# A change to a kernel

A Trainium2 kernel in Tile for eight cores. Each change is traced through the code before it is run; then its result is given, and at the end why.

## The inputs

From the reference program:

~~~python
kernel_name = 'mk_xattn_seq_d2_seqx_r8_d16588'
~~~

The reference program's inputs, by name, type and shape, before any split over the cores:

~~~text
x: bfloat16 [8, 100, 128]
ctx_1024: bfloat16 [8, 1444, 128]
L0_xattn_wq: bfloat16 [128, 1024]
L0_xattn_wk: bfloat16 [128, 1024]
L0_xattn_wv: bfloat16 [128, 1024]
L0_xattn_wo: bfloat16 [1024, 128]
L0_xattn_norm_w: bfloat16 [128]
~~~

## The kernel

This version passes the check below.

~~~python
from concourse import bass, mybir
from concourse.masks import make_identity
BF = mybir.dt.bfloat16
F32 = mybir.dt.float32
ALU = mybir.AluOpType
ACT = mybir.ActivationFunctionType
AX = mybir.AxisListType
ET = mybir.EngineType
NQ, D, NH = 100, 128, 16
NKV = 1444
NT = 12
KT = [122, 122] + [120] * 10
OFF = [sum(KT[:t]) for t in range(NT)]
KW = [128 if t % 4 < 3 and t != 1 or t == NT - 1 else KT[t] for t in range(NT)]
HEADS = [0, 2, 1, 3, *range(4, NH, 2), *range(5, NH, 2)]
GROUPS = [(0, 4), (4, 4), (8, 4), (12, 3)]
LAST = len(GROUPS) - 1
BLOCKS = [(0, 4), (4, 8), (8, 10), (10, 12)]
SHIFT2 = 30.0
def input_shard_spec():
    b = ("core_a", "core_b", "hbm")
    return {
        "x": (b, None, None), "ctx_1024": (b, None, None), "L0_xattn_wv": (None, b), "L0_xattn_wo": (b, None),
    }
def kernel(tc, ins, outs):
    with tc.manual_schedule(engines={ET.PE, ET.Activation, ET.DVE, ET.SP, ET.Pool}):
        body(tc, ins, outs)
def body(tc, ins, outs):
    nc = tc.nc
    x, ctx = ins["x"], ins["ctx_1024"]
    wq, wk, wv, wo = (ins["L0_xattn_" + k] for k in ("wq", "wk", "wv", "wo"))
    nw = ins["L0_xattn_norm_w"]
    out = outs[0]
    v, s, g, pe, sy = nc.vector, nc.scalar, nc.gpsimd, nc.tensor, nc.sync
    with tc.sbuf_pool(name="sb", bufs=1) as sb, tc.sbuf_pool(name="pp", bufs=20) as pp, tc.sbuf_pool(
        name="pl", bufs=2
    ) as pl, tc.psum_pool(name="ps", bufs=4) as ps, tc.psum_pool(name="pc", bufs=2) as pc, tc.psum_pool(
        name="pm", bufs=2
    ) as pm:
        x_sb = sb.tile([NQ, D], BF, name="x_sb")
        nw_sb = sb.tile([D, 1], BF, name="nw_sb")
        wq_sb = sb.tile([D, 256], BF, name="wq_sb")
        wk_sb = sb.tile([D, 256], BF, name="wk_sb")
        wq_my = sb.tile([D, 128], BF, name="wq_my")
        wk_my = sb.tile([D, 128], BF, name="wk_my")
        wv_sb = sb.tile([D, 128], BF, name="wv_sb")
        wo_sb = sb.tile([128, D], BF, name="wo_sb")
        cn = sb.tile([122, NT, D], BF, name="cn")
        c_main = ctx[0, 0:1440, :].rearrange("(p t) d -> p t d", t=NT)
        c_rest = ctx[0, 1440:1444, :].rearrange("(p t) d -> p t d", t=2)
        sy.dma_start(out=x_sb[:], in_=x[0, :, :])
        g.dma_start(out=nw_sb[:], in_=nw[:].unsqueeze(1))
        sy.dma_start(out=wk_sb[:], in_=wk[:, 0:256])
        sy.dma_start(out=wq_sb[:], in_=wq[:, 0:256])
        sy.dma_start(out=cn[0:120, 0:4, :], in_=c_main[:, 0:4, :])
        sy.dma_start(out=cn[120:122, 0:2, :], in_=c_rest)
        sy.dma_start(out=cn[0:120, 4:NT, :], in_=c_main[:, 4:NT, :])
        ones = sb.tile([128, 128], BF, name="ones")
        v.memset(ones[:], 1.0)
        ident = sb.tile([128, 128], BF, name="ident")
        make_identity(nc, ident[:])
        pid = g.partition_id()
        g.dma_start(out=wq_my[:], in_=wq[:, bass.ds(pid * 128, 128)])
        g.dma_start(out=wk_my[:], in_=wk[:, bass.ds(pid * 128, 128)])
        g.dma_start(out=wv_sb[:], in_=wv[:, :])
        g.dma_start(out=wo_sb[:], in_=wo[:, :])
        eps = sb.tile([128, 1], F32, name="eps")
        v.memset(eps[:], 1e-6)
        tiny = sb.tile([128, 2], F32, name="tiny")
        s.preload_act_table_set("natural_log_exp_and_others")
        qT = sb.tile([128, 2, NQ], BF, name="qT")
        cT = sb.tile([D, NKV + 8], BF, name="cT")
        v.memset(cT[:, NKV : NKV + 8], 0.0)
        rl_all = sb.tile([128, 17], F32, name="rl_all")
        v.memset(rl_all[:], 1.0)
        mine = sb.tile([NQ, D], BF, name="mine")
        identf = sb.tile([128, 128], F32, name="identf")
        g.tensor_copy(identf[:], ident[:])
        def warm(n, w=128):
            d = pc.tile([128, 512], F32, name="c")
            for _ in range(n):
                pe.matmul(d[:, 0:w], lhsT=ones[:, 0:128], rhs=ones[:, 0:w], start=True, stop=True)
        def warm2(n):
            d = pc.tile([128, 512], F32, name="c")
            for _ in range(n):
                pe.matmul(d[:, 0:128], lhsT=ones[:, 0:128], rhs=ones[:, 0:128], start=True, stop=True)
        wqT = sb.tile([128, 2, D], BF, name="wqT")
        wvT = sb.tile([128, 2, D], BF, name="wvT")
        v.memset(wqT[:], 0.0)
        v.memset(wvT[:], 0.0)
        wkT = sb.tile([128, 2, D], BF, name="wkT")
        wkT_my = sb.tile([128, D], BF, name="wkT_my")
        ma_my = sb.tile([128, D], BF, name="ma_my")
        ma = sb.tile([128, 8, D], BF, name="ma")
        mx_my = sb.tile([128, 3 * D], BF, name="mx_my")
        mx = sb.tile([128, 8, 3 * D], BF, name="mx")
        def share(dst, src):
            with tc.collective(replica_groups=[list(range(8))], shared_outs=[dst[:]], sems=1) as cc:
                (recv,) = cc.sems
                cc.remote_dma_broadcast_einops(dst[:], src[:], remote_sem=recv, repeat="R p f -> S p R f")
                cc.wait_inc(recv, 16, acquire=[dst[:]])
        def transpose(pool, tag, src, evacs, k=128):
            t_ps = pool.tile([128, 1024], BF, name=tag)
            pe.transpose(t_ps[:, 0:k], src, ident[0:k, 0:k])
            for f in evacs:
                f(t_ps)
        xsq = sb.tile([NQ, D], F32, name="xsq")
        st = sb.tile([NQ, 4], F32, name="st")
        dg = sb.tile([NQ, 2, NQ], BF, name="dg")
        rb = sb.tile([128, 1, NQ], F32, name="rb")
        xT = sb.tile([D, NQ], BF, name="xT")
        xnT = sb.tile([D, NQ], BF, name="xnT")
        qk = sb.tile([D, NH * NQ], BF, name="qk")
        ctp = {}
        def ctx_evac(b, eng):
            o, w = OFF[b * 4], sum(KT[b * 4 : b * 4 + 4])
            eng(cT[:, o : o + w], ctp[b][:, 0:w])
        def ctx_transpose(b, eng):
            t_ps = pm.tile([128, 1024], BF, name="m")
            o = OFF[b * 4]
            for t in range(b * 4, b * 4 + 4):
                k = KT[t]
                pe.transpose(t_ps[:, OFF[t] - o : OFF[t] - o + k], cn[0:k, t, :], ident[0:k, 0:k])
            ctp[b] = t_ps
            if eng:
                ctx_evac(b, eng)
        qkp = {}
        def qk_proj(p0, n):
            qkp[p0] = k_ps = pm.tile([128, 512], F32, name="m")
            for p in range(p0, p0 + n):
                h = HEADS[p]
                w = mx[:, h // 2, 0:D] if h % 2 else ma[:, h // 2, :]
                pe.matmul(k_ps[:, (p - p0) * NQ : (p - p0 + 1) * NQ], lhsT=w, rhs=xnT[:], start=True, stop=True)
        def qk_evac(p0, n, eng):
            eng(qk[:, p0 * NQ : (p0 + n) * NQ], qkp[p0][:, 0 : n * NQ])
        vcopy, scopy = v.tensor_copy, s.copy
        warm(16)
        transpose(pm, "m", x_sb[:], [lambda p: v.tensor_scalar(xT[:], p[:, 0:NQ], nw_sb[:], None, op0=ALU.mult)], NQ)
        s.activation(xsq[:], x_sb[:], ACT.Square, accum_out=st[:, 0:1])
        s.activation(st[:, 1:2], st[:, 0:1], ACT.Ln, bias=eps[0:NQ], scale=1.0 / D)
        s.activation(st[:, 2:3], st[:, 1:2], ACT.Exp, scale=-0.5)
        v.tensor_scalar(dg[:, 0, :], ident[0:NQ, 0:NQ], st[:, 2:3], None, op0=ALU.mult)
        v.scalar_tensor_tensor(
            dg[:, 1, :], ident[0:NQ, 0:NQ], st[:, 2:3], dg[:, 0, :], op0=ALU.mult, op1=ALU.subtract
        )
        warm(3)
        t_ps = pm.tile([128, 1024], BF, name="m")
        for j in range(2):
            pe.transpose(t_ps[:, j * D : (j + 1) * D], wk_sb[:, j * D : (j + 1) * D], ident[:])
        s.copy(wkT[:], t_ps[:, 0 : 2 * D].rearrange("p (j d) -> p j d", j=2))
        warm(2)
        q_ps = ps.tile([128, 512], F32, name="s")
        for j in range(2):
            pe.matmul(
                q_ps[:, j * NQ : (j + 1) * NQ], lhsT=wq_sb[:, j * D : (j + 1) * D], rhs=xT[:], start=True, stop=True
            )
        s.copy(qT[:], q_ps[:, 0 : 2 * NQ].rearrange("p (j q) -> p j q", j=2))
        warm(1)
        r_ps = ps.tile([128, 512], F32, name="s")
        pe.matmul(r_ps[:, 0:NQ], lhsT=ones[0:NQ, :], rhs=dg[:, 0, :], start=True, stop=False)
        c_ps = pm.tile([128, 1024], BF, name="m")
        def c_evac(t0, eng):
            o, w = OFF[t0], KT[t0] + KT[t0 + 1]
            eng(cT[:, o : o + w], c_ps[:, o : o + w])
        def c_part(t0, eng=None):
            for t in (t0, t0 + 1):
                pe.transpose(c_ps[:, OFF[t] : OFF[t] + KT[t]], cn[0 : KT[t], t, :], ident[0 : KT[t], 0 : KT[t]])
            if eng:
                c_evac(t0, eng)
        c_part(0)
        warm(0)
        pe.matmul(r_ps[:, 0:NQ], lhsT=ones[0:NQ, :], rhs=dg[:, 1, :], start=False, stop=True)
        s.copy(rb[:, 0, :], r_ps[:, 0:NQ])
        c_evac(0, scopy)
        k_ps = [ps.tile([128, 512], F32, name="s"), pc.tile([128, 512], F32, name="c")]
        for j in range(2):
            for a in range(2):
                h = slice(a * 64, a * 64 + 64)
                pe.matmul(k_ps[a][:, j * NQ : (j + 1) * NQ], lhsT=wkT[h, j, :], rhs=qT[h, j, :], start=True, stop=True)
        for j in range(2):
            v.tensor_tensor(
                qk[:, j * 200 : (j + 1) * 200].rearrange("p (t q) -> p t q", t=2),
                k_ps[j][:, 0:200].rearrange("p (t q) -> p t q", t=2), rb[:].to_broadcast([128, 2, NQ]), op=ALU.mult,
            )
        g.tensor_tensor(xnT[:], xT[:], rb[:, 0, :], op=ALU.mult)
        warm(3)
        def pair(lhsT, rhs):
            o_ps = pm.tile([128, 512], F32, name="m")
            for a in range(2):
                pe.matmul(o_ps[:, a * D : (a + 1) * D], lhsT=lhsT[:, a, :], rhs=rhs[:], start=True, stop=True)
            return o_ps
        def by_head(dst):
            return [
                lambda p: v.tensor_copy(dst[0:64, 0, :], p[0:64, 0:128]),
                lambda p: v.tensor_copy(dst[64:128, 1, :], p[64:128, 0:128]),
            ]
        def m_a():
            transpose(pc, "c", wq_my[:], by_head(wqT))
        def m_b():
            transpose(pc, "c", wk_my[:], [lambda p: v.tensor_copy(wkT_my[:], p[:, 0:128])])
        def m_c():
            o_ps = pair(wqT, wkT_my)
            v.tensor_copy(ma_my[:], o_ps[:, 0:D])
            share(ma, ma_my)
            v.tensor_copy(mx_my[:, 0:D], o_ps[:, D : 2 * D])
        def wvo_a():
            transpose(pm, "m", wv_sb[:], by_head(wvT))
        def wvo_b():
            o_ps = pair(wvT, wo_sb)
            v.tensor_copy(mx_my[:, D : 3 * D], o_ps[:, 0 : 2 * D])
            share(mx, mx_my)
        def wvo(p):
            h = HEADS[p]
            return mx[:, h // 2, (1 + h % 2) * D : (2 + h % 2) * D]
        CT = sb.tile([D, NH * NQ], BF, name="CT")
        xa = sb.tile([NQ, D], F32, name="xa")
        steps = [(gi, t) for gi in range(len(GROUPS)) for t in range(NT)]
        acc, pts, lss, aps = {}, {}, {}, {}
        def score_first():
            w, k = KW[0], KT[0]
            pts[0] = pt = pp.tile([128, 400], BF, name="pt")
            for a in (0, 200):
                sp = ps.tile([128, 512], F32, name="s")
                pe.matmul(sp[0:w, 0:200], lhsT=cT[:, 0:w], rhs=qk[:, a : a + 200], start=True, stop=True)
                s.activation(pt[0:k, a : a + 200], sp[0:k, 0:200], ACT.Exp)
        def score(i):
            if i == 0:
                return score_first()
            gi, t = steps[i]
            q0, n, k = GROUPS[gi][0] * NQ, GROUPS[gi][1] * NQ, KT[t]
            sp = ps.tile([128, 512], F32, name="s")
            w = KW[t]
            pe.matmul(sp[0:w, 0:n], lhsT=cT[:, OFF[t] : OFF[t] + w], rhs=qk[:, q0 : q0 + n], start=True, stop=True)
            pt = pp.tile([128, 400], BF, name="pt")
            s.activation(pt[0:k, 0:n], sp[0:k, 0:n], ACT.Exp)
            pts[i] = pt
        def add(i):
            gi, t = steps[i]
            n, k = GROUPS[gi][1] * NQ, KT[t]
            eng = v if t % 3 or gi == LAST and t == 9 else g
            if t < 3:
                lss[gi, t] = pts[i]
            else:
                ls = lss[gi, t % 3]
                eng.tensor_tensor(ls[0:k, 0:n], ls[0:k, 0:n], pts[i][0:k, 0:n], op=ALU.add)
        def merge(gi, j):
            n, k = GROUPS[gi][1] * NQ, KT[j]
            a, b = lss[gi, 1], lss[gi, j]
            v.tensor_tensor(a[0:k, 0:n], a[0:k, 0:n], b[0:k, 0:n], op=ALU.add)
        def pv(i):
            gi, t = steps[i]
            n, k = GROUPS[gi][1] * NQ, KT[t]
            if t == 0:
                acc[gi] = pc.tile([128, 512], F32, name="c")
            pe.matmul(
                acc[gi][:, 0:n], lhsT=cn[0:k, t, :], rhs=pts[i][0:k, 0:n], start=(t == 0), stop=(t == NT - 1)
            )
        def evac(gi):
            p0, nh = GROUPS[gi]
            v.tensor_copy(CT[:, p0 * NQ : (p0 + nh) * NQ], acc[gi][:, 0 : nh * NQ])
        def l_mm(l_ps, src, k, nh, first, last):
            n = nh * NQ
            for h in range(nh):
                w = min(128, n - h * NQ)
                pe.matmul(
                    l_ps[0:w, h : h + 1], lhsT=src[0:k, h * NQ : h * NQ + w], rhs=ones[0:k, 0:1],
                    start=(first and h == 0), stop=last, skip_group_check=True,
                )
        def sums(gi):
            aps[gi, "l"] = l_ps = pm.tile([128, 512], F32, name="m")
            l_mm(l_ps, lss[gi, 1], 122, GROUPS[gi][1], True, True)
        def recip(gi):
            p0, nh = GROUPS[gi]
            v.reciprocal(rl_all[0:NQ, p0 : p0 + nh], aps[gi, "l"][0:NQ, 0:nh])
        def a_mm(gi, h0, h1):
            p0 = GROUPS[gi][0]
            aps[gi, h0] = pm.tile([128, 512], F32, name="m")
            for h in range(h0, h1):
                pe.matmul(
                    aps[gi, h0][0:NQ, (h - h0) * D : (h - h0 + 1) * D], lhsT=CT[:, (p0 + h) * NQ : (p0 + h + 1) * NQ],
                    rhs=wvo(p0 + h), start=True, stop=True,
                )
        def a_add(gi, h0, h):
            p = GROUPS[gi][0] + h
            v.scalar_tensor_tensor(
                xa[:], aps[gi, h0][0:NQ, (h - h0) * D : (h - h0 + 1) * D], rl_all[0:NQ, p : p + 1], xa[:] if p else x_sb[:],
                op0=ALU.mult, op1=ALU.add,
            )
        LAG = 3
        todo = {
            0: [lambda: c_part(2, vcopy)],
            1: [m_a, lambda: ctx_transpose(1, vcopy)],
            2: [m_b],
            4: [m_c],
            5: [lambda: ctx_transpose(2, vcopy)],
            6: [wvo_a],
            8: [wvo_b],
        }
        for gi in range(1, len(GROUPS)):
            e = gi * NT - (5 if gi > 1 else 4)
            p0 = GROUPS[gi][0]
            for p, n, ev in ((p0, 2, vcopy), (p0 + 2, 2, scopy)) if gi == 1 else ((p0, 4, scopy),):
                todo.setdefault(e, []).append(lambda p=p, n=n: qk_proj(p, n))
                todo.setdefault(e + 1, []).append(lambda p=p, n=n, ev=ev: qk_evac(p, n, ev))
        def later(i, f, *a):
            todo.setdefault(i, []).append(lambda: f(*a))
        for gi in range(LAST):
            e = (gi + 1) * NT
            a = e + 6
            later(e + 1, merge, gi, 2)
            later(e + 2, merge, gi, 0)
            for d, f in ((e + 3, evac), (e + 5, sums), (e + 6, recip)):
                later(d, f, gi)
            nh = GROUPS[gi][1]
            for h0, h1 in ((0, 3), (3, nh)) if nh > 4 else ((0, nh),):
                later(a, a_mm, gi, h0, h1)
                for h in range(h0, h1):
                    later(a + 1 + h - h0, a_add, gi, h0, h)
                a += 6
        n_steps = len(steps)
        first_adds = {i: [] for i in range(8)}
        first_adds.update({8: range(0, 5), 9: (5, 6), 10: (7, 8, 9), 11: (10,), 12: (11,)})
        for i in range(n_steps):
            score(i)
            for j in first_adds.get(i, [i - 1]):
                add(j)
            if i >= LAG:
                pv(i - LAG)
            for f in todo.get(i, []):
                f()
        p_last = sb.tile([122, NT * NQ], BF, name="p_last")
        lq = slice((NH - 1) * NQ, NH * NQ)
        def score_last(b):
            t0, t1 = BLOCKS[b]
            sp = ps.tile([128, 512], F32, name="s")
            for t in range(t0, t1):
                pe.matmul(
                    sp[:, (t - t0) * NQ : (t - t0 + 1) * NQ], lhsT=cT[:, OFF[t] : OFF[t] + 128], rhs=qk[:, lq],
                    start=True, stop=True,
                )
            s.activation(p_last[:, t0 * NQ : t1 * NQ], sp[0:122, 0 : (t1 - t0) * NQ], ACT.Exp)
        def pv_last(b):
            for t in range(*BLOCKS[b]):
                k = KT[t]
                pe.matmul(
                    acc_last[:, 0:NQ], lhsT=cn[0:k, t, :], rhs=p_last[0:k, t * NQ : (t + 1) * NQ],
                    start=(t == 0), stop=(t == NT - 1),
                )
        def l_last_mm(b):
            for t in range(*BLOCKS[b]):
                k, w = KT[t], min(128, (NT - t) * NQ)
                pe.matmul(
                    l_ps[0:w, nh : nh + 1], lhsT=p_last[0:k, t * NQ : t * NQ + w], rhs=ones[0:k, 0:1],
                    start=(t == 0), stop=False, skip_group_check=True,
                )
        p0, nh = GROUPS[LAST]
        score_last(0)
        add(n_steps - 1)
        pv(n_steps - 3)
        score_last(1)
        pv(n_steps - 2)
        score_last(2)
        pv(n_steps - 1)
        score_last(3)
        merge(LAST, 2)
        merge(LAST, 0)
        acc_last = pc.tile([128, 512], F32, name="c")
        l_ps = ps.tile([128, 512], F32, name="s")
        for b in range(len(BLOCKS)):
            pv_last(b)
            if b < 2:
                l_last_mm(b)
        l_last_mm(2)
        l_last_mm(3)
        s.copy(CT[:, p0 * NQ : (p0 + nh) * NQ], acc[LAST][:, 0 : nh * NQ])
        s.copy(CT[:, lq], acc_last[:, 0:NQ])
        l_mm(l_ps, lss[LAST, 1], 122, nh, False, True)
        a_ps = [pool.tile([128, 512], F32, name=tag) for pool, tag in ((pm, "m"), (pm, "m"), (ps, "s"))]
        def a_last(h):
            return a_ps[max(h - 1, 0)][0:NQ, (h == 1) * D : ((h == 1) + 1) * D]
        for h in range(nh + 1):
            pe.matmul(
                a_last(h), lhsT=CT[:, (p0 + h) * NQ : (p0 + h + 1) * NQ], rhs=wvo(p0 + h), start=True, stop=True
            )
        rl = rl_all[0:NQ, p0:NH]
        v.reciprocal(rl, l_ps[0:NQ, 0 : nh + 1])
        a_sb = sb.tile([NQ, nh + 1, D], BF, name="a_sb")
        v.tensor_tensor(
            a_sb[:, 0:2, :], a_ps[0][0:NQ, 0 : 2 * D].rearrange("p (h d) -> p h d", h=2),
            rl[:, 0:2].unsqueeze(2).to_broadcast([NQ, 2, D]), op=ALU.mult,
        )
        for h in (2, 3):
            s.mul(a_sb[:, h, :], a_last(h), rl[:, h : h + 1])
        xp_ps = ps.tile([128, 512], F32, name="s")
        pe.matmul(xp_ps[:, 0:NQ], lhsT=xa[:], rhs=identf[0:NQ, 0:NQ], start=True, stop=False)
        warm2(5)
        for h in (2, 0, 1, 3):
            pe.matmul(xp_ps[:, 0:NQ], lhsT=a_sb[:, h, :], rhs=ident[0:NQ, 0:NQ], start=False, stop=(h == nh))
        warm2(4)
        xpT = sb.tile([D, NQ], BF, name="xpT")
        s.copy(xpT[:], xp_ps[:, 0:NQ])
        blocks = [(0, 2), (2, 6), (6, 10), (10, 12)]
        s2 = [ps.tile([128, 512], F32, name="s") for _ in blocks]
        for sp, (t0, t1) in zip(s2, blocks):
            for t in range(t0, t1):
                pe.matmul(
                    sp[:, (t - t0) * NQ : (t - t0 + 1) * NQ], lhsT=cT[:, OFF[t] : OFF[t] + 128], rhs=xpT[:],
                    start=True, stop=True,
                )
        for h in (3, 0, 1, 2):
            v.scalar_tensor_tensor(xa[:], a_last(h), rl[:, h : h + 1], xa[:], op0=ALU.mult, op1=ALU.add)
        p2 = sb.tile([122, NT, NQ], BF, name="p2")
        for sp, (t0, t1) in zip(s2, blocks):
            s.activation(
                p2[:, t0:t1, :], sp[0:122, 0 : (t1 - t0) * NQ].rearrange("p (t q) -> p t q", q=NQ), ACT.Exp,
                bias=-SHIFT2,
            )
        c2 = pc.tile([128, 512], F32, name="c")
        l2 = pm.tile([128, 512], F32, name="m")
        for t0, t1 in blocks:
            for t in range(t0, t1):
                k = KT[t]
                pe.matmul(l2[0:NQ, 0:1], lhsT=p2[0:k, t, :], rhs=ones[0:k, 0:1], start=(t == 0), stop=(t == NT - 1))
            for t in range(t0, t1):
                k = KT[t]
                pe.matmul(c2[0:NQ, 0:D], lhsT=p2[0:k, t, :], rhs=cn[0:k, t, :], start=(t == 0), stop=(t == NT - 1))
        rl2 = rl_all[0:NQ, NH : NH + 1]
        v.reciprocal(rl2, l2[0:NQ, 0:1])
        v.scalar_tensor_tensor(mine[:], c2[0:NQ, 0:D], rl2, xa[:], op0=ALU.mult, op1=ALU.add)
        okt = sb.tile([128, 2, NH + 1], F32, name="okt")
        cnt = sb.tile([128, 1], BF, name="cnt")
        fl = sb.tile([1, 1], F32, name="fl")
        v.tensor_scalar(okt[:, 0, :], rl_all[:], 1e-30, None, op0=ALU.is_gt)
        v.scalar_tensor_tensor(
            okt[:, 1, :], rl_all[:], 1e26, okt[:, 0, :], op0=ALU.is_lt, op1=ALU.mult, accum_out=cnt[:]
        )
        f_ps = pm.tile([128, 512], F32, name="m")
        pe.matmul(f_ps[0:1, 0:1], lhsT=cnt[:], rhs=ones[:, 0:1], start=True, stop=True)
        v.tensor_scalar(fl[:], f_ps[0:1, 0:1], 128.0 * (NH + 1) - 0.5, None, op0=ALU.is_gt)
        H = NQ // 2
        every = sb.tile([H, 8, 2 * D], BF, name="every")
        fe = sb.tile([1, 8, 1], F32, name="fe")
        ov = out[:, :, :].rearrange("r (p t) d -> p r (t d)", t=2)
        parts = [(0, 18), (18, H)]
        with tc.collective(replica_groups=[list(range(8))], shared_outs=[every[:], fe[:]], sems=3) as cc:
            for (a, b), sem in zip(parts, cc.sems):
                cc.remote_dma_broadcast_einops(
                    every[a:b], mine[2 * a : 2 * b, :], remote_sem=sem, repeat="R (p t) f -> S p R (t f)", sizes={"t": 2}
                )
            cc.remote_dma_broadcast_einops(fe[:], fl[:], remote_sem=cc.sems[2], repeat="R p f -> S p R f")
            for (a, b), sem in zip(parts, cc.sems):
                cc.wait_inc(sem, 16, acquire=[every[a:b]])
            cc.wait_inc(cc.sems[2], 16, acquire=[fe[:]])
        for a, b in parts:
            sy.dma_start(out=ov[a:b], in_=every[a:b])
        fs = sb.tile([1, 1], F32, name="fs")
        fi = sb.tile([1, 1], mybir.dt.int32, name="fi")
        v.tensor_reduce(fs[:], fe[:, :, 0], axis=AX.X, op=ALU.add)
        v.tensor_scalar(fi[:], fs[:], 7.5, None, op0=ALU.is_lt)
        bad = nc.values_load(fi[0:1, 0:1], min_val=0, max_val=1)
        def row_softmax(lhs, m, dst):
            sp = [ps.tile([128, 512], F32, name="s") for _ in range(3)]
            w = [sum(KT[b * 4 : b * 4 + 4]) for b in range(3)]
            mx = fbp.tile([128, 8], F32, name="mx")
            p = fbp.tile([128, NKV], BF, name="p")
            pT = fbp.tile([122, NT, 128], BF, name="pT")
            for b in range(3):
                o = OFF[b * 4]
                pe.matmul(sp[b][0:m, 0 : w[b]], lhsT=lhs, rhs=cT[:, o : o + w[b]], start=True, stop=True)
                v.tensor_reduce(mx[0:m, b : b + 1], sp[b][0:m, 0 : w[b]], axis=AX.X, op=ALU.max)
            v.tensor_reduce(mx[0:m, 3:4], mx[0:m, 0:3], axis=AX.X, op=ALU.max)
            v.tensor_scalar(mx[0:m, 3:4], mx[0:m, 3:4], -1.0, None, op0=ALU.mult)
            for b in range(3):
                o = OFF[b * 4]
                s.activation(
                    p[0:m, o : o + w[b]], sp[b][0:m, 0 : w[b]], ACT.Exp, bias=mx[0:m, 3:4],
                    accum_out=mx[0:m, 4 + b : 5 + b],
                )
            v.tensor_reduce(mx[0:m, 7:8], mx[0:m, 4:7], axis=AX.X, op=ALU.add)
            v.reciprocal(mx[0:m, 7:8], mx[0:m, 7:8])
            for b in range(3):
                tp = pm.tile([128, 1024], BF, name="m")
                for t in range(b * 4, b * 4 + 4):
                    o = (t % 4) * 128
                    pe.transpose(tp[0 : KT[t], o : o + m], p[0:m, OFF[t] : OFF[t] + KT[t]], ident[0:m, 0:m])
                for t in range(b * 4, b * 4 + 4):
                    o = (t % 4) * 128
                    v.tensor_copy(pT[0 : KT[t], t, 0:m], tp[0 : KT[t], o : o + m])
            c = pc.tile([128, 512], F32, name="c")
            for t in range(NT):
                k = KT[t]
                pe.matmul(c[0:m, 0:D], lhsT=pT[0:k, t, 0:m], rhs=cn[0:k, t, :], start=(t == 0), stop=(t == NT - 1))
            v.tensor_scalar(dst, c[0:m, 0:D], mx[0:m, 7:8], None, op0=ALU.mult)
        with tc.If(bad != 0):
            with tc.sbuf_pool(name="fb", bufs=2) as fbp:
                with tc.For_i(0, NH * NQ, NQ) as q0:
                    lq = fbp.tile([D, NQ], BF, name="lq")
                    v.tensor_copy(lq[:], qk[:, bass.ds(q0, NQ)])
                    cf = fbp.tile([NQ, D], BF, name="cf")
                    row_softmax(lq[:], NQ, cf[:])
                    tp = pm.tile([128, 1024], BF, name="m")
                    pe.transpose(tp[:, 0:NQ], cf[:], ident[0:NQ, 0:NQ])
                    v.tensor_copy(CT[:, bass.ds(q0, NQ)], tp[:, 0:NQ])
                aT2 = ps.tile([128, 512], F32, name="s")
                a2 = ps.tile([128, 512], F32, name="s")
                for p in range(NH):
                    cq = CT[:, p * NQ : (p + 1) * NQ]
                    pe.matmul(aT2[:, 0:NQ], lhsT=wvo(p), rhs=cq, start=(p == 0), stop=False)
                    pe.matmul(a2[0:NQ, 0:D], lhsT=cq, rhs=wvo(p), start=(p == 0), stop=(p == NH - 1))
                pe.matmul(aT2[:, 0:NQ], lhsT=x_sb[:], rhs=ident[0:NQ, 0:NQ], start=False, stop=True)
                xpT2 = fbp.tile([D, NQ], BF, name="xpT2")
                v.tensor_copy(xpT2[:], aT2[:, 0:NQ])
                xa2 = fbp.tile([NQ, D], F32, name="xa2")
                v.tensor_tensor(xa2[:], a2[0:NQ, 0:D], x_sb[:], op=ALU.add)
                c2f = fbp.tile([NQ, D], F32, name="c2f")
                row_softmax(xpT2[:], NQ, c2f[:])
                fin = fbp.tile([128, D], BF, name="fin")
                v.memset(fin[:], 0.0)
                v.tensor_tensor(fin[0:NQ, :], c2f[:], xa2[:], op=ALU.add)
                ev2 = fbp.tile([128, 8, D], BF, name="ev2")
                with tc.collective(replica_groups=[list(range(8))], shared_outs=[ev2[:]], sems=1) as cc:
                    (recv,) = cc.sems
                    cc.remote_dma_broadcast_einops(ev2[:], fin[:], remote_sem=recv, repeat="R p f -> S p R f")
                    cc.wait_inc(recv, 16, acquire=[ev2[:]])
                sy.dma_start(out=out[:, :, :].rearrange("r q d -> q r d"), in_=ev2[0:NQ, :, :])
~~~

## The check

Each version is built for the chip and then run in the instruction-level simulator with its race detector on. The run must end, and the outputs must be finite and agree with the reference within bounds. A version can fail by a data race, a semaphore race, a deadlock, NaN or inf, wrong values, a read of memory that it has not written, or a refusal by the build. The simulator fills memory that was never written with NaN and refuses most reads of bytes that still belong to an earlier tile. Tile gives a tile its slot at its first write; tiles of one tag take their slots in the order in which the code first writes them, while other ready work may be reordered; a deadlock over slots is found when the kernel is built. The race detector takes semaphore waits and drains, with what follows from them, as order. Queue order serves between TensorE's matmuls and transposes, except in the row-tile case below; on another engine it does not order a compute instruction's write after an earlier compute instruction's read, whatever the distance. It also counts as data races, when nothing orders them, two engines on one PSUM bank and 32-partition quadrant, reads included; two matmuls from different row tiles of one tiling mode into one bank and quadrant; and two Pool instructions in which different Q7 cores both read or both write the same 16 partitions, the cores being counted from each operand's start partition. A wait on an engine's compute instruction covers its earlier compute instructions. Most reads of SBUF or PSUM bytes last written under another tensor's name are refused, padding included.

## Change 1, to the kernel above

~~~diff
--- before.py
+++ after.py
@@ -46,6 +46,7 @@
         wv_sb = sb.tile([D, 128], BF, name="wv_sb")
         wo_sb = sb.tile([128, D], BF, name="wo_sb")
         cn = sb.tile([122, NT, D], BF, name="cn")
+        ca = sb.tile([122, NT, 132], BF, name="ca")
         c_main = ctx[0, 0:1440, :].rearrange("(p t) d -> p t d", t=NT)
         c_rest = ctx[0, 1440:1444, :].rearrange("(p t) d -> p t d", t=2)
         sy.dma_start(out=x_sb[:], in_=x[0, :, :])
@@ -71,6 +72,7 @@
         qT = sb.tile([128, 2, NQ], BF, name="qT")
         cT = sb.tile([D, NKV + 8], BF, name="cT")
         v.memset(cT[:, NKV : NKV + 8], 0.0)
+        v.memset(ca[:, :, D : D + 1], 1.0)
         rl_all = sb.tile([128, 17], F32, name="rl_all")
         v.memset(rl_all[:], 1.0)
         mine = sb.tile([NQ, D], BF, name="mine")
@@ -183,28 +185,27 @@
                 k_ps[j][:, 0:200].rearrange("p (t q) -> p t q", t=2), rb[:].to_broadcast([128, 2, NQ]), op=ALU.mult,
             )
         g.tensor_tensor(xnT[:], xT[:], rb[:, 0, :], op=ALU.mult)
-        warm(3)
         def pair(lhsT, rhs):
             o_ps = pm.tile([128, 512], F32, name="m")
             for a in range(2):
                 pe.matmul(o_ps[:, a * D : (a + 1) * D], lhsT=lhsT[:, a, :], rhs=rhs[:], start=True, stop=True)
             return o_ps
-        def by_head(dst):
+        def by_head(dst, eng):
             return [
-                lambda p: v.tensor_copy(dst[0:64, 0, :], p[0:64, 0:128]),
-                lambda p: v.tensor_copy(dst[64:128, 1, :], p[64:128, 0:128]),
+                lambda p: eng(dst[0:64, 0, :], p[0:64, 0:128]),
+                lambda p: eng(dst[64:128, 1, :], p[64:128, 0:128]),
             ]
         def m_a():
-            transpose(pc, "c", wq_my[:], by_head(wqT))
+            transpose(pc, "c", wq_my[:], by_head(wqT, scopy))
         def m_b():
-            transpose(pc, "c", wk_my[:], [lambda p: v.tensor_copy(wkT_my[:], p[:, 0:128])])
+            transpose(pm, "m", wk_my[:], [lambda p: v.tensor_copy(wkT_my[:], p[:, 0:128])])
         def m_c():
             o_ps = pair(wqT, wkT_my)
             v.tensor_copy(ma_my[:], o_ps[:, 0:D])
             share(ma, ma_my)
             v.tensor_copy(mx_my[:, 0:D], o_ps[:, D : 2 * D])
         def wvo_a():
-            transpose(pm, "m", wv_sb[:], by_head(wvT))
+            transpose(pm, "m", wv_sb[:], by_head(wvT, vcopy))
         def wvo_b():
             o_ps = pair(wvT, wo_sb)
             v.tensor_copy(mx_my[:, D : 3 * D], o_ps[:, 0 : 2 * D])
@@ -212,6 +213,8 @@
         def wvo(p):
             h = HEADS[p]
             return mx[:, h // 2, (1 + h % 2) * D : (2 + h % 2) * D]
+        m_a()
+        warm(1)
         CT = sb.tile([D, NH * NQ], BF, name="CT")
         xa = sb.tile([NQ, D], F32, name="xa")
         steps = [(gi, t) for gi in range(len(GROUPS)) for t in range(NT)]
@@ -288,14 +291,16 @@
             )
         LAG = 3
         todo = {
-            0: [lambda: c_part(2, vcopy)],
-            1: [m_a, lambda: ctx_transpose(1, vcopy)],
-            2: [m_b],
-            4: [m_c],
-            5: [lambda: ctx_transpose(2, vcopy)],
-            6: [wvo_a],
-            8: [wvo_b],
+            0: [lambda: c_part(2, vcopy), m_b],
+            1: [lambda: ctx_transpose(1, vcopy)],
+            2: [m_c],
+            4: [lambda: ctx_transpose(2, vcopy)],
+            5: [wvo_a],
+            6: [wvo_b],
         }
+        for c in range(4):
+            w = slice(3 * c, 3 * c + 3)
+            todo.setdefault(16 + 4 * c, []).append(lambda w=w: g.tensor_copy(ca[:, w, 0:D], cn[:, w, :]))
         for gi in range(1, len(GROUPS)):
             e = gi * NT - (5 if gi > 1 else 4)
             p0 = GROUPS[gi][0]
@@ -416,16 +421,11 @@
                 bias=-SHIFT2,
             )
         c2 = pc.tile([128, 512], F32, name="c")
-        l2 = pm.tile([128, 512], F32, name="m")
-        for t0, t1 in blocks:
-            for t in range(t0, t1):
-                k = KT[t]
-                pe.matmul(l2[0:NQ, 0:1], lhsT=p2[0:k, t, :], rhs=ones[0:k, 0:1], start=(t == 0), stop=(t == NT - 1))
-            for t in range(t0, t1):
-                k = KT[t]
-                pe.matmul(c2[0:NQ, 0:D], lhsT=p2[0:k, t, :], rhs=cn[0:k, t, :], start=(t == 0), stop=(t == NT - 1))
+        for t in range(NT):
+            k = KT[t]
+            pe.matmul(c2[0:NQ, 0:129], lhsT=p2[0:k, t, :], rhs=ca[0:k, t, 0:129], start=(t == 0), stop=(t == NT - 1))
         rl2 = rl_all[0:NQ, NH : NH + 1]
-        v.reciprocal(rl2, l2[0:NQ, 0:1])
+        v.reciprocal(rl2, c2[0:NQ, 128:129])
         v.scalar_tensor_tensor(mine[:], c2[0:NQ, 0:D], rl2, xa[:], op0=ALU.mult, op1=ALU.add)
         okt = sb.tile([128, 2, NH + 1], F32, name="okt")
         cnt = sb.tile([128, 1], BF, name="cnt")
~~~

### Trace

1. The hunks in order:
   - `ca`, a new SBUF tile [122, 12, 132] BF16 in `sb` (3168 bytes a partition).
   - `v.memset(ca[:, :, D : D + 1], 1.0)`, writing column 128 of every t.
   - `warm(3)` is removed after the `xnT` multiply. `by_head` takes an engine. `m_a` evacuates by `s.copy`. `m_b` moves from `pc`/"c" to `pm`/"m". `wvo_a` keeps DVE.
   - `m_a()` and `warm(1)` run before the steps loop.
   - `todo` moves: m_b to 0, ctx 1 stays at 1, m_c to 2, ctx 2 to 4, wvo_a to 5, wvo_b to 6.
   - Four Pool copies from `cn[:, w, :]` into `ca[:, w, 0:D]` at steps 16, 20, 24 and 28.
   - The second attention drops `l2` and accumulates 129 columns into `c2`; the reciprocal reads `c2` column 128.

2. Tag "c" (two slots). In writing order: earlier warm tiles, `k_ps[1]`, the `m_a` tile, the `warm(1)` tile, then `acc[0]`, first written by `pv(0)` at step 3. Does any tile wait on something that comes later? The `m_a` tile needs a warm tile's slot. `warm(1)` needs the slot of `k_ps[1]`, freed by the DVE multiply into `qk[:, 200:400]`, which rests only on `rb` and earlier matmuls. `acc[0]` needs one of the two slots: that of `m_a` is freed by two ScalarE copies queued ahead of the first score's Exp, and that of `warm(1)` by its own matmul. `m_a` waits for the `wq_my` DMA, which waits for nothing in the loop. No cycle is formed.

3. Tag "m" (two slots). `t_ps` of wk comes first, then `c_ps`, held until `c_evac(2)` inside `c_part(2, vcopy)` at step 0. `m_b` at step 0 takes the slot of `t_ps`, freed by the `wkT` copy. `ctx_transpose(1)` at step 1 takes the slot of `c_ps`, freed by that DVE evacuation. `m_c` at step 2 takes the slot of `m_b`, freed by `v.tensor_copy(wkT_my[:], ...)`. Then ctx 2, wvo_a and wvo_b alternate, each freed by a DVE copy, and `qk_proj(4, 2)` follows at step 8. Each release is queued ahead of the next need.

4. Data order for the moved blocks.
   - `wqT` is zeroed by `v.memset(wqT[:], 0.0)` and then half-written by ScalarE. Tile derives that cross-engine wait from the tile accesses, and `pair(wqT, wkT_my)` at step 2 follows both writers.
   - Score at t=4 reads `cT` from OFF[4]=484, written by ctx 1 at step 1. Score at t=8 reads OFF[8]=964, written by ctx 2 at step 4.
   - Score at t=2 reads columns 244 to 371, covered by t=2 and 3 of `c_part(2)` at step 0.
   - `ma` is shared at step 2 and first used by `qk_proj` at step 8. `mx_my` gets `0:D` in m_c and `D:3*D` in wvo_b before its share at step 6.
   
   Nothing is read ahead of its writer here.

5. The new second pass. `c2[0:NQ, 0:129]` is 129 fp32 columns, 516 bytes, inside one 2 KiB bank. A single group starts at t=0 and stops at t=11, so no second start clears it. The Trainium skill's PSUM page states that first_mm clears the written bits of the whole bank on the touched quadrants; with sum and product now in one group, that does no harm. The matmul's moving operand is `ca[0:k, t, 0:129]`: columns 0 to 127 come from the Pool copies and column 128 from the memset. With k=122 for t=0,1 and 120 otherwise, every consumed element has a named writer. Column 128 is the sum of p2, as `l2` was.

6. Source of the Pool copies. Who writes `cn[:, w, :]`? The tile has 122 partitions. Its only writers are three DMAs:
   - `cn[0:120, 0:4, :]` from `c_main`;
   - `cn[120:122, 0:2, :]` from `c_rest`;
   - `cn[0:120, 4:NT, :]`.
   
   So partitions 120 and 121 hold data for t=0 and t=1 only. At t=2 to 11 those two partitions, 128 elements each, are written by nothing: no memset of `cn` exists.

7. The copy trips by hand.
   - c=0, step 16: w = slice(0, 3), reading `cn[0:122, 0:3, :]`. At t=0 and 1 all 122 rows are written; at t=2 rows 120 and 121 are not.
   - c=1, step 20: t=3 to 5, rows 120 and 121 unwritten in all three.
   - c=3, step 28: t=9 to 11, the same.
   
   Does another access narrow this? The slice's leading `:` is the full 122 partitions. All earlier uses of `cn` limit themselves: `cn[0:k, t, :]` in `pv`, `cn[0:k, t, :]` in `ctx_transpose`, `cn[0 : KT[t], t, :]` in `c_part`. The copy is the first access to touch those bytes.

8. Could those bytes belong to something written? `cn` is in `sb` with bufs=1 under its own name, so no earlier write stands under that name. The check fills them with NaN and counts a read of unwritten memory as a failure. The NaN copied into `ca[120:122, 2.., 0:128]` is never consumed, since matmuls take 0:120 there, so the outputs would be finite. The fault lies in the Pool read itself, at step 16, ahead of any output.

9. Remaining places. The Pool neighbours are adds and copies that all start at partition 0, so each core keeps its own 16 partitions. The memset column and the copied columns are disjoint. The copies read SBUF and write SBUF, legal for GpSimd, and are BF16 on both sides. About 3 KiB of SBUF growth is small. The removed `l2` takes its own accumulation and bank with it; the reciprocal now waits on `c2`, which DVE alone reads after the last matmul.

10. Weighing: slots, ordering and the new sum column hold. The read of `cn[120:122, 2, :]` in the first Pool copy is certain on every schedule, and no line writes it. The forecast is a refused read of never-written memory at the step-16 copy; an alternative label would be NaN on the way, from the same bytes.

Verdict before the run: it reads memory that it has not written, or goes out of bounds (chance of passing: 6 in 100).

### Result

The version read memory that it had not written, or went out of bounds.

~~~text
concourse.bass_interp.WorkerFailure: Worker process crashed during simulation: 1 (exit code 1), 2 (exit code 1), 3 (exit code 1), 4 (exit code 1), 5 (exit code 1), 6 (exit code 1), 7 (exit code 1), 8 (exit code 1)
Worker 1 raised RuntimeError: Attempt to read data for sbuf tensor cn_122 (id: 14) accessed memory that's partially uninitialized
(The other workers' errors are in this exception's `raised`, and on stderr.)
~~~

## Trying a fix

Steps 6 to 8 of the trace already found this fault: the message's partially uninitialized sbuf tensor cn_122 is `cn`, of whose partitions 120 and 121 only t=0 and t=1 are filled. The repair must keep the four Pool copies to written rows, which are also all that `ca[0:k, t, 0:129]` consumes.

~~~diff
--- before.py
+++ after.py
@@ -299,7 +299,7 @@
             6: [wvo_b],
         }
-        for c in range(4):
-            w = slice(3 * c, 3 * c + 3)
-            todo.setdefault(16 + 4 * c, []).append(lambda w=w: g.tensor_copy(ca[:, w, 0:D], cn[:, w, :]))
+        for c, (t0, t1) in enumerate([(0, 2), (2, 5), (5, 8), (8, NT)]):
+            k, w = KT[t0], slice(t0, t1)
+            todo.setdefault(16 + 4 * c, []).append(lambda k=k, w=w: g.tensor_copy(ca[0:k, w, 0:D], cn[0:k, w, :]))
         for gi in range(1, len(GROUPS)):
             e = gi * NT - (5 if gi > 1 else 4)
~~~

The first copy takes 122 rows of t=0 and 1; the other three take 120 rows of t=2 to 11, so every source byte has a DMA behind it and every row the second pass reads is filled. There are still four copies, all starting at partition 0, so the Q7 cores keep their rows. The remaining risk is a fault in the moved blocks or the 129-column group that the early stop hid; the slot orders recounted show none. Chance of passing: 88 in 100.

The patched version passed the check.

The pass confirms that the rows never written were the one fault the check found in the failing version, and that the moved blocks and the 129-column group hold; the patched version was not run on a chip. The patch cures the fault, adds no order and gives up nothing of the change: four Pool copies remain at the same steps. Another place to mend is the tile itself, by zeroing `cn` before its DMAs, which no run tested.

## Why change 1 failed

The deciding rule is the checker's, as the check's text and the message give it: most reads of memory never written, this Pool copy's included, are refused, even where nothing uses the value. In the kernel before the change every read of `cn` stops at `0:k` or `0 : KT[t]`.

On a chip (not run) the stray rows would only be copied into `ca[120:122, 2:, 0:D]`, which the matmul's `ca[0:k, t, 0:129]` with k=120 never reads, so the output would not change: checker only.

The trace in hindsight. The forecast was right. Steps 6 and 7 decided it, by listing the three DMA writers against the full-partition slice. One detail is false: step 3 says `t_ps` of wk comes first in tag "m", but the tile of `transpose(pm, "m", x_sb[:], ...)` is written before it, and `c_ps` is the third tile; the later slot argument does not change. The result settles step 10's alternative label: the read itself was refused before any NaN was reported. The failing version got past the build, where a deadlock over slots would have been found, so the absence of a slot deadlock argued in steps 2 and 3 holds. The failing run does not settle the ordering of step 4 or the second pass of step 5, but the patched version keeps those lines and passes.

To carry over. When a new instruction reads a buffer that is filled in pieces, compare its range in partitions and columns, slice by slice, with what each earlier write filled, even if later readers ignore the extra elements.
